# A change to a kernel

A Trainium2 kernel in raw Bass. Each change is traced through the code before it is run; then its result is given, and at the end why.

## The inputs

The reference program's inputs, by name, type and shape:

~~~text
L0_attn_x: float32 [4, 1024, 256]
L0_attn_w_q: float32 [256, 256]
L0_attn_w_k: float32 [256, 64]
L0_attn_w_v: float32 [256, 64]
L0_attn_w_o: float32 [256, 256]
L0_attn_attn_norm_w: float32 [256]
L0_attn_moe_norm_w: float32 [256]
L0_attn_gate_w: float32 [256, 8]
L0_attn_w1: float32 [8, 256, 128]
L0_attn_w3: float32 [8, 256, 128]
L0_attn_w2: float32 [8, 128, 256]
L0_ffn_gate_w: float32 [704, 256]
L0_ffn_up_w: float32 [704, 256]
L0_ffn_down_w: float32 [256, 704]
L0_ffn_gate_s: float32 [704]
L0_ffn_up_s: float32 [704]
L0_ffn_down_s: float32 [256]
~~~

## The kernel

This version passes the check below. Parts that the changes do not touch are left out, as marked.

~~~python
from contextlib import ExitStack
import numpy as np
import concourse.bass as bass
from concourse import mybir
P = 128
F32 = mybir.dt.float32
F32R = mybir.dt.float32r
BF16 = mybir.dt.bfloat16
ALU = mybir.AluOpType
ACT = mybir.ActivationFunctionType
AX_X = mybir.AxisListType.X
B, L, D = 4, 1024, 256
NH, NKV, HD = 16, 4, 16
NE, INTER = 8, 128
FI = 704
EPS = 1e-5
SCALE = HD ** -0.5
ROPE_BASE = 10000.0
TILES = L // P
CH = 512
CHUNKS = L // CH
CT = CH // P
KD = D // P
FM = -(-FI // P)
FIP = FM * P
GH = NH // NKV
QK = (NH + NKV) * HD
QKV = QK + NKV * HD
NEG = -1e30
TERMS = [(0, 0), (0, 1), (1, 0), (1, 1), (0, 2), (2, 0)]
SROWS = len(TERMS) * HD
MROWS = 3
QH = NH // 2
VW = 32
# ... lines 35 to 59 left out
    plan, todo = todo[:LEAD], todo[LEAD:]
# ... lines 61 to 65 left out
        before = GROUPS[turn_of(g, c) - 1] if (g, c) != (0, 0) else None
# ... lines 67 to 81 left out
LEAD = 41
# ... lines 83 to 85 left out
SLOTS = 5
NORM_JOBS = 4
# ... lines 88 to 97 left out
BESIDE_EXPERTS = {
# ... lines 99 to 102 left out
    (4, "a"): [("hmt", 1, 0), ("hmt_lo", 1, 0)], (4, "b"): [("hmt", 1, 1), ("hmt_lo", 1, 1)], (5, "b"): [("lg", 1)],
# ... lines 104 to 117 stand in the diff
        if s[0] == "score":
# ... lines 119 to 130 left out
    def __init__(self, sem, per, base=0):
        self.sem, self.per, self.base = sem, per, base
    def at(self, b, k):
        return b * self.per + (k + self.base)
def build(nc, x, w_q, w_k, w_v, w_o, attn_w, moe_w, gate_w, w1, w3, w2,
          fg_w, fu_w, fd_w, fg_s, fu_s, fd_s, cos2, sin2, out):
    plan = attention_plan()
    units = [smax_units(c) for c in range(CHUNKS)]
    order = {}
    for step in plan:
        order[step] = sum(1 for s in order if s[0] == step[0])
    N_MAX, N_STEP = sum(1 for s in plan if s[0] == "max"), sum(1 for s in plan if s[0] == "score")
    N_HALF = NKV * CHUNKS
# ... lines 144 to 150 stand in the diff
    ctx = ExitStack()
    with ctx:
        def sb(name, shape, dt):
            return ctx.enter_context(nc.sbuf_tensor(name, shape, dt))
        def sem(name):
            return ctx.enter_context(nc.semaphore(name))
        def count(name, per, base=0):
            return Count(sem(name), per, base)
        def pair(name, shape):
            return [sb(name + "_hi", shape, F32R), sb(name + "_lo", shape, F32R)]
        wqkv = pair("wqkv", [P, KD, QKV])
# ... lines 162 to 167 left out
        fup = pair("fup", [P, KD, FIP])
# ... lines 169 to 180 left out
        cos_t = sb("cos_t", [P, TILES, HD], F32)
        sin_t = sb("sin_t", [P, TILES, HD], F32)
# ... lines 183 to 189 left out
        ratt = sb("ratt", [P, TILES], F32)
        ptmp = sb("ptmp", [P, 8], F32)
        unread = sb("unread", [P, 2], F32)
        xnT = pair("xnT", [P, KD, L])
        gsil = sb("gsil", [P, TILES, D], F32)
        vt = sb("vt", [P, TILES, NKV, VW], F32)
# ... lines 196 to 208 left out
        def shared(*stages):
# ... lines 210 to 218 left out
            ctx.enter_context(nc.sbuf_tensor("hold_" + stages[0][0][0], [P, max(sizes)], mybir.dt.uint8))
# ... lines 220 to 225 left out
        ((pexp,), (xn, sgf, hd_hi, hd_lo), (_, gu_hi, gu_lo)) = shared(
            [("pexp", [P, 4, 2, CH], F32)],
            [("xn", [P, CT, D], F32), ("sgf", [P, 2, CH], F32),
             ("hd_hi", [P, 2, CH], F32R), ("hd_lo", [P, 2, CH], F32R)],
            [("below_gu", [P, CT, D], F32), ("gu_hi", [P, 3, CH], F32R), ("gu_lo", [P, 3, CH], F32R)])
# ... lines 231 to 233 left out
        ((ao, ot), (qk, ra, rb, rr)) = shared(
            [("ao", [P, TILES, D], F32), ("ot", [P, 2, CH], F32)],
            [("qk", [P, 4, QK], F32), ("ra", [P, 2, QK], F32), ("rb", [P, 2, QK], F32),
             ("rr", [P, 2, 3, P], F32)])
# ... lines 238 to 240 left out
        ps_spare = ctx.enter_context(nc.psum_tensor("ps_spare", [P, 2, 512], F32))
        ps_main = ctx.enter_context(nc.psum_tensor("ps_main", [P, 4, 512], F32))
        ps_acc = ctx.enter_context(nc.psum_tensor("ps_acc", [P, 2, 512], F32))
# ... lines 244 to 246 left out
        small_in = sem("small_in")
# ... lines 248 to 251 left out
        w_lo_done = sem("w_lo_done")
# ... lines 253 to 258 left out
        ratt_done = count("ratt_done", CHUNKS, CHUNKS)
        xt_ps = count("xt_ps", NORM_JOBS, NORM_JOBS)
        xhi_done = count("xhi_done", NORM_JOBS, NORM_JOBS)
        xlo_done = count("xlo_done", NORM_JOBS, NORM_JOBS)
        qkv_ps = count("qkv_ps", TILES)
        qkv_out = count("qkv_out", TILES)
        ra_done = count("ra_done", TILES)
        rb_done = count("rb_done", TILES)
        rope_done = count("rope_done", TILES)
# ... lines 268 to 270 left out
        parts_ps = count("parts_ps", TILES)
# ... lines 272 to 274 left out
        fu_ps = count("fu_ps", CHUNKS * FM)
# ... lines 276 to 282 left out
        gmul_done = count("gmul_done", 2 * CHUNKS, 1)
# ... lines 284 to 333 left out
        staged = [
            ("wqkv", wqkv, KD * QKV, "norm_a"),
            ("fgate", fgate, KD * FIP, None),
            ("fup", fup, KD * FIP, None),
            ("fdown", fdown, FM * D, None),
            ("wo", wo, KD * D, None),
# ... lines 340 to 364 left out
        def split_views(name, half, src):
            if name == "wqkv":
                return [(o, i, norm_a[:, k:k + 1]) for o, i, k in turned(half, src)]
            if name in ("wgate", "wg1", "wu3"):
                n = src.shape[1] // KD
                return [(flat(half)[:, k * n:(k + 1) * n], src[:, k * n:(k + 1) * n], norm_m[:, k:k + 1])
                        for k in range(KD)]
            return [(flat(half), src, None)]
# ... lines 373 to 378 stand in the diff
            if c:
                return ps_spare[:, 1, :]
            if kind in ("lt", "ct"):
# ... lines 382 to 390 left out
        def _(sp):
# ... lines 392 to 400 left out
            def small():
                sp.dma_start(cos_t[:, :, :], cos2.rearrange("(t p) n -> p t n", p=P)).then_inc(small_in, 16)
                sp.dma_start(down_s[:, :], fd_s.rearrange("(k p) -> p k", p=P),
                             allow_slow_non_contiguous=True).then_inc(small_in, 16)
                sp.dma_start(sin_t[:, :, :], sin2.rearrange("(t p) n -> p t n", p=P)).then_inc(small_in, 16)
# ... lines 406 to 496 left out
            sp.wait_ge(out_sem.sem, out_sem.at(B, 0))
        @block.gpsimd
        def _(pool):
# ... lines 500 to 507 left out
            def link(ins):
                n[0] += 1
                ins.then_inc(pchain0, 1)
# ... lines 511 to 515 left out
            def factors(b, c, link):
                t = slice(c * CT, (c + 1) * CT)
                wait_apart(pool, st_done.sem, st_done.at(b, c + 1))
                link(nc.gpsimd.tensor_scalar(ptmp[:, 0:CT], mv[:, t, 1], EPS, None, ALU.add))
                link(nc.gpsimd.tensor_tensor(rstd[:, t], ptmp[:, 0:CT], half_neg[:, 0:CT], ALU.pow))
                link(nc.gpsimd.tensor_tensor(nmr[:, t], mv[:, t, 0], rstd[:, t], ALU.mult))
                nc.gpsimd.tensor_scalar(nmr[:, t], nmr[:, t], -1.0, None, ALU.mult).then_inc(rstd_done.sem, 1)
                link(nc.gpsimd.tensor_tensor(ptmp[:, 4:8], rstd[:, t], rstd[:, t], ALU.mult))
                link(nc.gpsimd.tensor_tensor(ptmp[:, 4:8], ptmp[:, 4:8], mv[:, t, 1], ALU.mult))
                link(nc.gpsimd.tensor_scalar(ptmp[:, 4:8], ptmp[:, 4:8], EPS, None, ALU.add))
                nc.gpsimd.tensor_tensor(ratt[:, t], ptmp[:, 4:8], half_neg[:, 0:CT], ALU.pow)\
                    .then_inc(ratt_done.sem, 1)
            for c in range(CHUNKS):
                factors(-1, c, link)
            nc.gpsimd.memset(identb[:, :], 0.0).then_inc(out_sem.sem, 1)
            nc.gpsimd.memset(causal[:, :], 0.0).then_inc(fin_done.sem, 1)
            nc.gpsimd.memset(vt[:, :, :, :], 1.0).then_inc(gmul_done.sem, 1)
            nc.gpsimd.memset(cT[:, :, :], 0.0)
            link(nc.gpsimd.memset(pick[:, :, :], 0.0))
            nc.gpsimd.affine_select(out=identb[:, :], in_=identb[:, :], compare_op=ALU.not_equal, fill=1.0, base=0,
                                    pattern=[[-1, P]], channel_multiplier=1)
            nc.gpsimd.affine_select(out=causal[:, :], in_=causal[:, :], compare_op=ALU.is_ge, fill=NEG,
                                    base=CH - P, pattern=[[-1, CH]], channel_multiplier=1)
            for part in range(3):
                link(nc.gpsimd.affine_select(out=pick[:, :, :], in_=pick[:, :, :], compare_op=ALU.not_equal, fill=1.0,
# ... lines 541 to 562 stand in the diff
                            c, = at
                            pool.wait_ge(st2_done.sem, st2_done.at(b, c + 1))
                            link(nc.gpsimd.tensor_tensor(ptmp2[:, c, :], mv2[:, c, :, 0], mv2[:, c, :, 0], ALU.mult))
                            link(nc.gpsimd.tensor_tensor(ptmp2[:, c, :], ptmp2[:, c, :], mv2[:, c, :, 1], ALU.add))
                            link(nc.gpsimd.tensor_scalar(ptmp2[:, c, :], ptmp2[:, c, :], EPS, None, ALU.add))
                            nc.gpsimd.tensor_tensor(r2[:, c, :], ptmp2[:, c, :], half_neg[:, 0:CT], ALU.pow)\
# ... lines 569 to 574 stand in the diff
                    _, g, c, _ = s
# ... lines 576 to 588 left out
                def ones_below_k():
# ... lines 590 to 607 stand in the diff
                    if j >= 2:
# ... lines 609 to 615 stand in the diff
                    pool_side([s])
# ... lines 617 to 624 left out
                for n in range(N_EX):
# ... lines 626 to 628 left out
                        pool.wait_ge(md_ps.sem, md_ps.at(b, n - 2))
# ... lines 630 to 644 stand in the diff
                act.wait_ge(w_in[n % SLOTS], landed(name))
# ... lines 646 to 675 stand in the diff
                                         ps_spare[:, 1, 0:3 * P].rearrange("p (a t) -> p a t", a=3), ACT.Copy)\
                        .then_inc(phi_done.sem, 1)
                def part_mid(i):
                    act.wait_ge(pr_done.sem, pr_done.at(b, i + 1))
                    nc.scalar.activation(qkT[:, 3:6, i * P:(i + 1) * P], rr[:, i % 2, :, :], ACT.Copy)\
                        .then_inc(pmid_done.sem, 1)
                def ffn_tail(c):
# ... lines 683 to 685 left out
                    for k in range(KD):
                        last = nc.scalar.activation(gsT[:, k, c * CH:(c + 1) * CH], ps_acc[:, k, :], ACT.Silu,
# ... lines 688 to 703 stand in the diff
                    if j >= 2:
# ... lines 705 to 720 stand in the diff
                    for kind, *at in steps:
                        if kind == "ao":
                            c, k = at
                            act.wait_ge(aot_ps.sem, aot_ps.at(b, c * KD + k + 1))
                            if c:
                                act.wait_ge(wo_ps.sem, wo_ps.at(b, 2 * c))
                            nc.scalar.activation(aoT[0][:, k, :], side("ao", c, k), ACT.Copy)\
                                .then_inc(aohi_done.sem, 1)
                        elif kind == "hmt":
                            c, k = at
                            act.wait_ge(hmt_ps.sem, hmt_ps.at(b, c * KD + k + 1))
                            nc.scalar.activation(hmT[0][:, k, c * CH:(c + 1) * CH], side("hmt", c, k),
                                                 ACT.Copy).then_inc(hmhi_done.sem, 1)
                        elif kind == "lg":
                            c, = at
                            act.wait_ge(lg_ps.sem, lg_ps.at(b, c + 1))
                            nc.scalar.activation(lgT[:, c, :], side("lg", c)[0:NE, :], ACT.Copy)\
                                .then_inc(lg_out.sem, 1)
                        elif kind == "e":
                            c, = at
                            act.wait_ge(d_done.sem, d_done.at(b, c + 1))
                            nc.scalar.activation(rs[:, 5, :], rs[:, 4, :], ACT.Exp).then_inc(e_done.sem, 1)
                        elif kind == "ct_out":
                            c, = at
                            act.wait_ge(ct_ps.sem, ct_ps.at(b, c + 1))
                            nc.scalar.activation(cT[0:3 * NE, c, :],
# ... lines 747 to 753 stand in the diff
                        _, g, c, kt = s
                        q0 = max(0, kt - c * CT) * P
                        w = CH - q0
                        for pr in range(2):
# ... lines 758 to 761 left out
                            nc.scalar.activation(pexp[:, n % 4, :, 0:w], ps_main[:, 2 * pr:2 * pr + 2, 0:w], ACT.Exp,
                                                 scale=SCALE).then_inc(exp_done.sem, 1)
                    if s[0] == "value" and s[3] == (s[2] + 1) * CT - 1:
# ... lines 765 to 769 left out
                        nc.scalar.activation(ot[:, h % 2, :], ps_acc[:, h % 2, :], ACT.Copy).then_inc(ot_done.sem, 1)
                for n in range(N_EX):
# ... lines 772 to 774 left out
                    nc.scalar.activation(sgm[:, n % 2, :], ps_main[:, n % 2, :], ACT.Silu).then_inc(msil_done.sem, 1)
                    act_side(BESIDE_EXPERTS.get((n, "a"), []))
                    act.wait_ge(mh_done.sem, mh_done.at(b, n + 1))
                    if n >= 3:
# ... lines 779 to 784 stand in the diff
        def _(dve):
            def stats(c, src, got, link):
# ... lines 787 to 793 left out
            def normalise(b, c, src=xr):
# ... lines 795 to 797 left out
                for t in range(CT):
# ... lines 799 to 809 stand in the diff
                linked[0] += 1
                ins.then_inc(dchain0, 1)
                wait(dve, dchain0, linked[0])
            def low(n):
                name, halves, cols, _ = staged[n]
                src = stage_w[:, n % SLOTS, 0:cols]
                dve.wait_ge(w_hi_done, n + 1)
                for (o, i, factor), (hi, _, _) in zip(split_views(name, halves[1], src), split_views(name, halves[0], src)):
                    if factor is None:
                        last = nc.vector.tensor_tensor(o, i, hi.bitcast(F32), ALU.subtract)
                    else:
                        last = nc.vector.scalar_tensor_tensor(out=o, in0=i, scalar=factor, in1=hi.bitcast(F32),
                                                              op0=ALU.mult, op1=ALU.subtract)
                last.then_inc(w_lo_done, 1)
# ... lines 824 to 827 left out
            stats(1, gsil, first_x, link)
# ... lines 829 to 840 stand in the diff
                    dve.wait_ge(w_lo_done, 4)
                    for m, t in enumerate((fgate, fup, fdown)):
                        last = nc.vector.tensor_reduce(low_max[:, m:m + 1], flat(t[1]).bitcast(F32), AX_X, ALU.max,
                                                       apply_absolute_value=True)
# ... lines 845 to 854 stand in the diff
                def link(ins, wait=None):
                    k[0] += 1
                    ins.then_inc(dchain, 1)
                    if wait:
                        wait(dve, dchain, b * DCHAIN + k[0])
                    else:
# ... lines 861 to 885 stand in the diff
                        dve.wait_ge(parts_out.sem, parts_out.at(b, i - 1))
                    nc.vector.tensor_tensor(rr[:, i % 2, :, :], ps_spare[:, 1, 0:3 * P].rearrange("p (a t) -> p a t", a=3),
                                            qkT[:, 0:3, i * P:(i + 1) * P], ALU.subtract).then_inc(pr_done.sem, 1)
                def part_low(i):
                    dve.wait_ge(pmid_done.sem, pmid_done.at(b, i + 1))
                    t = slice(i * P, (i + 1) * P)
                    nc.vector.tensor_tensor(qkT[:, 6:9, t], rr[:, i % 2, :, :], qkT[:, 3:6, t], ALU.subtract)\
                        .then_inc(parts_out.sem, 1)
                def spare_step(s):
                    if s[0] == "max":
# ... lines 896 to 900 left out
                        dst = mxa[:, g % 2, j0:j0 + nj, qt] if k0 == 0 else mxb[:, g % 2, j0:j0 + nj, qt - CT]
# ... lines 902 to 923 left out
                    elif s[0] == "turn":
                        _, g, c = s
                        dve.wait_ge(max_ps.sem, max_ps.at(b, spare[s] + 1))
                        src = ps_spare[:, bank_of(s), :].rearrange("p (t j e) -> p t j e", t=CT, j=GH)
# ... lines 928 to 930 left out
                        for t in range(CT):
                            o = ao[:, c * CT + t, g * GH * HD:(g + 1) * GH * HD].rearrange("p (j e) -> p j e", j=GH)
                            last = nc.vector.tensor_tensor(
                                o, src[:, t, :, 0:HD],
# ... lines 935 to 947 stand in the diff
                    dve.wait_ge(fsil_done.sem, fsil_done.at(b, j + 1))
# ... lines 949 to 958 stand in the diff
                def route(c, part):
# ... lines 960 to 995 left out
                def add_moe(c):
                    dve.wait_ge(md_ps.sem, md_ps.at(b, (c + 1) * NE))
                    for u in range(2):
                        i = c * CT + 2 * u
                        v = x1[:, i:i + 2, :].rearrange("p t d -> p (t d)")
                        last = nc.vector.tensor_tensor(v, v, ps_acc[:, u, :], ALU.add)
# ... lines 1002 to 1014 left out
                def dve_side(steps):
                    for kind, *at in steps:
# ... lines 1017 to 1050 left out
                        elif kind == "stats":
                            stats(at[0], xr, lambda t: got_x(TILES + t), link)
# ... lines 1053 to 1059 stand in the diff
                            finish(*at)
                def residual_x(c, u):
                    i = c * CT + 2 * u
                    for n in (i, i + 1):
                        got_x(n)
                        nc.vector.tensor_scalar(x1[:, n, :], xr[:, n % 4, :], rstd[:, n:n + 1], nmr[:, n:n + 1],
                                                ALU.mult, ALU.add).then_inc(x_used.sem, 1)
                def residual(c, u):
# ... lines 1068 to 1071 left out
                    nc.vector.tensor_tensor(v, v, side("wo", c, u), ALU.add).then_inc(x1_done.sem, 1)
# ... lines 1073 to 1104 left out
        def _(pe):
            def three(out_ap, a, bb, a_sel, b_sel, ks, first=True, last=True, without=None):
                passes = {None: ((0, 0), (0, 1), (1, 0)), "a": ((0, 0), (0, 1)), "b": ((0, 0), (1, 0))}[without]
                todo = [(k, x, y) for k in ks for x, y in passes]
                for n, (k, x, y) in enumerate(todo):
# ... lines 1110 to 1141 stand in the diff
                    last.then_inc(parts_ps.sem, 1)
# ... lines 1143 to 1149 left out
                def spare_step(s):
                    if s[0] == "max":
# ... lines 1152 to 1167 left out
                        ins.then_inc(max_ps.sem, 1)
# ... lines 1169 to 1186 left out
                def pe_side(steps):
                    for kind, *at in steps:
# ... lines 1189 to 1212 left out
                        elif kind == "hmt":
# ... lines 1214 to 1223 left out
                            ins.then_inc(hmt_ps.sem, 1)
                        elif kind == "lg":
                            c, = at
                            pe.wait_ge(hmlo_done.sem, hmlo_done.at(b, (c + 1) * KD))
                            three(side("lg", c)[0:NE, :], wgate, hmT, lambda a, k: a[:, k, :],
                                  lambda a, k: a[:, k, c * CH:(c + 1) * CH], range(KD)).then_inc(lg_ps.sem, 1)
                        elif kind == "lt":
# ... lines 1231 to 1234 left out
                            for t in range(CT):
                                ins = nc.tensor.transpose(side("lt", c)[:, t * NE:(t + 1) * NE],
                                                          lgT[:, c, t * P:(t + 1) * P], ident[0:NE, 0:NE])
                            ins.then_inc(lt_ps.sem, 1)
                        elif kind == "last":
                            spare_step(last_turn)
                        elif kind == "ct":
# ... lines 1242 to 1244 left out
                            for t in range(CT):
                                ins = nc.tensor.transpose(o[:, t * P:(t + 1) * P],
                                                          cpart[:, t, :, :].rearrange("p a e -> p (a e)"), identb[:, :])
# ... lines 1248 to 1260 stand in the diff
                                pe.wait_ge(mu_used.sem, mu_used.at(b, N_EX - 1 + u))
                            else:
                                pe.wait_ge(xlo_done.sem, xlo_done.at(b, NORM_JOBS - 1 + u))
                            for t in range(2):
                                i = c * CT + 2 * u + t
                                for k in range(KD):
                                    ins = nc.tensor.transpose(gate_bank(c, u)[:, (t * KD + k) * P:(t * KD + k + 1) * P],
                                                              gsT[:, k, i * P:(i + 1) * P], ident[:, :])
                            ins.then_inc(gt_ps.sem, 1)
                def down(j, between):
                    c, m = divmod(j, FM)
                    pe.wait_ge(flo_done.sem, flo_done.at(b, j + 1))
                    if m == 0:
                        if c == 0:
                            pe.wait_ge(moe_added.sem, moe_added.at(b, 0))
# ... lines 1276 to 1289 stand in the diff
                    w_of = lambda t, k: t[:, k, m * P:(m + 1) * P]
                    if j >= 2:
# ... lines 1292 to 1315 stand in the diff
                        _, g, c, kt, pr = s
                        q0 = max(c * CH, kt * P)
# ... lines 1318 to 1328 left out
                        for j in range(2):
                            ins = nc.tensor.matmul(ps_main[:, 2 * pr + j, 0:w],
# ... lines 1331 to 1333 left out
                        ins.then_inc(st_ps.sem, 1)
# ... lines 1335 to 1388 left out
                def down2(n):
# ... lines 1390 to 1395 left out
                    for t in range(CT):
                        ins = three(ps_acc[:, t // 2, t % 2 * D:(t % 2 + 1) * D], gu, wd2,
                                    lambda a, k: a[:, n % 3, t * P:(t + 1) * P], lambda a, k: a[:, e, :], [0],
                                    first=(e == 0 and t % 2 == 0), last=(e == NE - 1))
                    ins.then_inc(md_ps.sem, 1)
                for n in range(N_EX):
# ... lines 1402 to 1410 left out
                    if n == NE:
                        pe_side(BESIDE_EXPERTS.get((n, "a"), []))
                        gate(n + 1)
# ... lines 1414 to 1419 stand in the diff
            low_halves = pe.value_load(flag[:, :].bitcast(mybir.dt.int32))
# ... lines 1421 to 1457 left out
~~~

## The check

Each version is built for the chip and then run in the instruction-level simulator with its race detector on. The run must end, and the outputs must be finite and agree with the reference within bounds. A version can fail by a data race, a semaphore race, a deadlock, NaN or inf, wrong values, a read of memory that it has not written, or a refusal by the build. The simulator fills memory that was never written with NaN and refuses most reads of bytes that still belong to an earlier tile.

## Change 1, to the kernel above

~~~diff
--- before.py
+++ after.py
@@ -104,14 +104,17 @@
     (6, "a"): [("lt", 1), ("route", 1, 0)], (6, "b"): [("route", 1, 1), ("e", 1)], (7, "a"): [("route", 1, 2)],
     (7, "b"): [("route", 1, 3)], (8, "a"): [("ct", 1), ("ct_out", 1)],
     (8, "b"): [("stats", 0)], (9, "b"): [("add", 0), ("norm", 0)], (10, "b"): [("stats", 1), ("xt", 0)],
-    (11, "b"): [("xt", 1)], (12, "b"): [("norm", 1)], (13, "b"): [("xt", 2)], (14, "a"): [("finish", 0, 0)],
-    (14, "b"): [("xt", 3)], (15, "a"): [("finish", 0, 1)],
+    (11, "b"): [("xt", 1)], (12, "b"): [("norm", 1), ("qkv", 0)], (13, "a"): [("qkv", 1)], (13, "b"): [("xt", 2)],
+    (14, "a"): [("finish", 0, 0), ("rope", 0)], (14, "b"): [("xt", 3)], (15, "a"): [("finish", 0, 1)],
+    (15, "b"): [("qkv", 2)],
 }
-EARLY_FROM, EARLY = 6, 6
+BEHIND_EXPERTS = [("qkv", 3)]
+EARLY_FROM, EARLY = 4, 5
+AHEAD = 4
 def early_steps(plan, j):
     lead = [s for s in plan if s[0] != "score"][:next(n for n, s in enumerate(plan) if s[0] == "score")]
     part = lead[EARLY * (j - EARLY_FROM):EARLY * (j - EARLY_FROM + 1)] if j >= EARLY_FROM else []
-    return part[:2], part[2:]
+    return part
 def micro_steps(steps):
     main, side, out = [], [], []
     for s in steps:
@@ -144,7 +147,7 @@
     spare = {s: n for n, s in enumerate(s for s in plan if s[0] in ("max", "mrow", "turn"))}
     N_SPARE = len(spare)
     early = [early_steps(plan, j) for j in range(CHUNKS * FM)]
-    late = plan[sum(len(a) + len(b) for a, b in early):-1]
+    late = plan[sum(len(e) for e in early):-1]
     last_turn = plan[-1]
     def bank_of(s):
         return 1 if s == last_turn else spare[s] % 2
@@ -373,6 +376,10 @@
         def blocks(t):
             return (t[:, 0:NH * HD].rearrange("p (a r h) -> p a r h", a=2, r=HD),
                     t[:, NH * HD:QK].rearrange("p (a r h) -> p a r h", a=1, r=HD))
+        def qkv_bank(i):
+            return ps_spare[:, 1 if i < AHEAD else 0, :]
+        def norm_bank(b, q):
+            return ps_spare[:, 1, :] if b >= 0 else ps_spare[:, q, :] if q < KD else ps_acc[:, q - KD, :]
         def gate_bank(c, u):
             return ps_main[:, 2 + u, :] if c else ps_spare[:, 1, :]
         def side(kind, c, n=0):
@@ -541,22 +548,24 @@
                                              base=-part * NE, pattern=[[-1, NE], [0, P]], channel_multiplier=1))
             nc.gpsimd.iota(ramp[:, :, :], pattern=[[0, CT], [-1, NE]], base=NE, channel_multiplier=0,
                            allow_small_or_imprecise_dtypes=True).then_inc(consts, 1)
+            def rope(b, i):
+                pool.wait_ge(qkv_out.sem, qkv_out.at(b, i + 1))
+                if i >= 2:
+                    pool.wait_ge(rope_done.sem, rope_done.at(b, i - 1))
+                cos = cos_t[:, i, :].rearrange("p (a r h) -> p a r h", a=1, h=1)
+                for o, s in zip(blocks(ra[:, i % 2, :]), blocks(qk[:, i % 4, :])):
+                    last = nc.gpsimd.tensor_tensor(o, s, cos.to_broadcast(list(o.shape)), ALU.mult)
+                last.then_inc(ra_done.sem, 1)
+            pool.wait_ge(small_in, 16 * 7)
+            for i in range(AHEAD):
+                rope(0, i)
             pool.wait_ge(w_lo_done, len(staged))
-            pool.wait_ge(small_in, 16 * 7)
             def body(b):
                 k = [0]
                 def link(ins):
                     k[0] += 1
                     ins.then_inc(pchain, 1)
                     wait_apart(pool, pchain, b * PCHAIN + k[0])
-                def rope(i):
-                    pool.wait_ge(qkv_out.sem, qkv_out.at(b, i + 1))
-                    if i >= 2:
-                        pool.wait_ge(rope_done.sem, rope_done.at(b, i - 1))
-                    cos = cos_t[:, i, :].rearrange("p (a r h) -> p a r h", a=1, h=1)
-                    for o, s in zip(blocks(ra[:, i % 2, :]), blocks(qk[:, i % 4, :])):
-                        last = nc.gpsimd.tensor_tensor(o, s, cos.to_broadcast(list(o.shape)), ALU.mult)
-                    last.then_inc(ra_done.sem, 1)
                 def pool_side(steps):
                     for kind, *at in steps:
                         if kind == "r2":
@@ -569,6 +578,8 @@
                                 .then_inc(r2_done.sem, 1)
                         elif kind == "stats":
                             factors(b, at[0], link)
+                        elif kind == "qkv" and b + 1 < B:
+                            rope(b + 1, at[0])
                 def max_parts(s):
                     if s[0] != "max" or s[3] != len(units[s[2]]) - 1:
                         return
@@ -590,18 +601,16 @@
                     pool.wait_ge(w_lo_done, len(staged))
                     pool.wait_ge(flo_done.sem, flo_done.at(b, TILES))
                     ready = sum(s[0] == "max" and s[3] == len(units[s[2]]) - 1 for j in range(TILES)
-                                for s in early[j][0] + early[j][1])
+                                for s in early[j])
                     if ready:
                         pool.wait_ge(mpart_done.sem, mpart_done.at(b, ready))
                     pool.wait_ge(ra_done.sem, ra_done.at(b, TILES))
                     nc.gpsimd.memset(ks[SROWS:SROWS + MROWS, :, :], -1.0).then_inc(ones_done, 1)
                     pool.wait_ge(ones_done, 1)
-                rope(0)
-                rope(1)
                 for j in range(CHUNKS * FM):
-                    for i in (2 * j + 2, 2 * j + 3):
+                    for i in (2 * j + AHEAD, 2 * j + AHEAD + 1):
                         if i < TILES:
-                            rope(i)
+                            rope(b, i)
                     if b == 0 and j == TILES:
                         ones_below_k()
                     pool.wait_ge(fhi_done.sem, fhi_done.at(b, j + 1))
@@ -609,7 +618,7 @@
                         pool.wait_ge(fd_ps.sem, fd_ps.at(b, j - 1))
                     nc.gpsimd.tensor_tensor(hd_lo[:, j % 2, :], sgf[:, j % 2, :], hd_hi[:, j % 2, :].bitcast(F32),
                                             ALU.subtract).then_inc(flo_done.sem, 1)
-                    for s in early[j][0] + early[j][1]:
+                    for s in early[j]:
                         max_parts(s)
                 for s in late:
                     max_parts(s)
@@ -630,15 +639,16 @@
                     nc.gpsimd.tensor_tensor(gu_lo[:, n % 3, :], sgm[:, n % 2, :], gu_hi[:, n % 3, :].bitcast(F32),
                                             ALU.subtract).then_inc(mlo_done.sem, 1)
                     pool_side(BESIDE_EXPERTS.get((n, "b"), []))
+                pool_side(BEHIND_EXPERTS)
                 assert k[0] == PCHAIN, k[0]
             for b in range(B):
                 body(b)
         @block.scalar
         def _(act):
-            def take_norm(b, q, bank):
+            def take_norm(b, q):
                 c, k = divmod(q, KD)
                 act.wait_ge(xt_ps.sem, xt_ps.at(b, q + 1))
-                nc.scalar.activation(xnT[0][:, k, c * CH:(c + 1) * CH], ps_spare[:, bank, :], ACT.Copy)\
+                nc.scalar.activation(xnT[0][:, k, c * CH:(c + 1) * CH], norm_bank(b, q), ACT.Copy)\
                     .then_inc(xhi_done.sem, 1)
             def high(n):
                 name, halves, cols, _ = staged[n]
@@ -646,30 +656,36 @@
                 for o, i, factor in split_views(name, halves[0], stage_w[:, n % SLOTS, 0:cols]):
                     last = nc.scalar.activation(o, i, ACT.Copy, scale=1.0 if factor is None else factor)
                 last.then_inc(w_hi_done, 1)
+            def take_qkv(b, i):
+                act.wait_ge(qkv_ps.sem, qkv_ps.at(b, i + 1))
+                if i >= 4:
+                    act.wait_ge(parts_ps.sem, parts_ps.at(b, i - 3))
+                if i % CT == 0:
+                    act.wait_ge(ratt_done.sem, ratt_done.at(b, i // CT + 1 - CHUNKS))
+                nc.scalar.activation(qk[:, i % 4, :], qkv_bank(i)[:, 0:QK], ACT.Copy, scale=ratt[:, i:i + 1])
+                nc.scalar.activation(vt[:, i, :, 0:HD],
+                                     qkv_bank(i)[:, QK:QKV].rearrange("p (h e) -> p h e", e=HD),
+                                     ACT.Copy, scale=ratt[:, i:i + 1]).then_inc(qkv_out.sem, 1)
             act.wait_ge(norm_in, 16 * 2)
             high(0)
-            take_norm(-1, 0, 0)
-            take_norm(-1, 1, 1)
+            take_norm(-1, 0)
+            take_norm(-1, 1)
             high(1)
-            take_norm(-1, 2, 0)
-            take_norm(-1, 3, 1)
-            for n in range(2, len(staged)):
+            take_qkv(0, 0)
+            take_norm(-1, 2)
+            take_norm(-1, 3)
+            high(2)
+            take_qkv(0, 1)
+            high(3)
+            take_qkv(0, 2)
+            take_qkv(0, 3)
+            for n in range(4, len(staged)):
                 high(n)
             act.wait_ge(small_in, 16 * 7)
             act.wait_ge(consts, 3)
             def preload(n, function):
                 nc.scalar.activation(unread[:, n:n + 1], half_neg[:, 0:1], function)
             def body(b):
-                def take_qkv(i):
-                    act.wait_ge(qkv_ps.sem, qkv_ps.at(b, i + 1))
-                    if i >= 4:
-                        act.wait_ge(parts_ps.sem, parts_ps.at(b, i - 3))
-                    if i == 0:
-                        act.wait_ge(ratt_done.sem, ratt_done.at(b, 0))
-                    nc.scalar.activation(qk[:, i % 4, :], ps_spare[:, 0, 0:QK], ACT.Copy, scale=ratt[:, i:i + 1])
-                    nc.scalar.activation(vt[:, i, :, 0:HD],
-                                         ps_spare[:, 0, QK:QKV].rearrange("p (h e) -> p h e", e=HD),
-                                         ACT.Copy, scale=ratt[:, i:i + 1]).then_inc(qkv_out.sem, 1)
                 def part_hi(i):
                     act.wait_ge(parts_ps.sem, parts_ps.at(b, i + 1))
                     nc.scalar.activation(qkT[:, 0:3, i * P:(i + 1) * P],
@@ -688,16 +704,14 @@
                                                     scale=down_s[:, k:k + 1])
                     last.then_inc(gsil_done.sem, 1)
                 preload(0, ACT.Silu)
-                take_qkv(0)
-                take_qkv(1)
                 for j in range(CHUNKS * FM):
                     c, m = divmod(j, FM)
-                    if 1 <= j <= TILES // 2:
-                        part_hi(2 * j - 2)
-                    if 2 * j + 2 < TILES:
-                        take_qkv(2 * j + 2)
-                    if 1 <= j <= TILES // 2:
-                        part_mid(2 * j - 2)
+                    if 2 * j < TILES:
+                        part_hi(2 * j)
+                    if 2 * j + AHEAD < TILES:
+                        take_qkv(b, 2 * j + AHEAD)
+                    if 2 * j < TILES:
+                        part_mid(2 * j)
                     if c and m == 1:
                         ffn_tail(c - 1)
                     act.wait_ge(fg_ps.sem, fg_ps.at(b, j + 1))
@@ -705,16 +719,16 @@
                         act.wait_ge(flo_done.sem, flo_done.at(b, j - 1))
                     nc.scalar.activation(sgf[:, j % 2, :], ps_main[:, j % 2, :], ACT.Silu, scale=scale_g[:, m:m + 1])\
                         .then_inc(fsil_done.sem, 1)
-                    if 1 <= j <= TILES // 2:
-                        part_hi(2 * j - 1)
-                    if 2 * j + 3 < TILES:
-                        take_qkv(2 * j + 3)
+                    if 2 * j < TILES:
+                        part_hi(2 * j + 1)
+                    if 2 * j + AHEAD < TILES:
+                        take_qkv(b, 2 * j + AHEAD + 1)
                     act.wait_ge(fh_done.sem, fh_done.at(b, j + 1))
                     if j >= 2:
                         act.wait_ge(fd_ps.sem, fd_ps.at(b, j - 1))
                     nc.scalar.activation(hd_hi[:, j % 2, :], sgf[:, j % 2, :], ACT.Copy).then_inc(fhi_done.sem, 1)
-                    if 1 <= j <= TILES // 2:
-                        part_mid(2 * j - 1)
+                    if 2 * j < TILES:
+                        part_mid(2 * j + 1)
                 ffn_tail(CHUNKS - 1)
                 preload(1, ACT.Exp)
                 def act_side(steps):
@@ -747,7 +761,9 @@
                                                  side("ct", c)[0:3 * NE, :].bitcast(BF16)[:, 0:CH], ACT.Copy)\
                                 .then_inc(ct_done.sem, 1)
                         elif kind == "xt":
-                            take_norm(b, at[0], 1)
+                            take_norm(b, at[0])
+                        elif kind == "qkv" and b + 1 < B:
+                            take_qkv(b + 1, at[0])
                 for s in late:
                     act_side([s])
                     if s[0] == "score":
@@ -779,6 +795,7 @@
                         act.wait_ge(md_ps.sem, md_ps.at(b, n - 2))
                     nc.scalar.activation(gu_hi[:, n % 3, :], sgm[:, n % 2, :], ACT.Copy).then_inc(mhi_done.sem, 1)
                     act_side(BESIDE_EXPERTS.get((n, "b"), []))
+                act_side(BEHIND_EXPERTS)
             for b in range(B):
                 body(b)
         @block.vector
@@ -799,11 +816,30 @@
                     i = c * CT + t
                     nc.vector.tensor_scalar(xn[:, t, :], src[:, t, :], rstd[:, i:i + 1], nmr[:, i:i + 1],
                                             ALU.mult, ALU.add).then_inc(x_used.sem, 1)
-            def norm_low(b, q, bank):
+            def rope(b, i):
+                pair = ((i, 0), (i + 1, 1))
+                if i:
+                    dve.wait_ge(rope_done.sem, rope_done.at(b, i))
+                for n, s in pair:
+                    sn = sin_t[:, n, :].rearrange("p (a e two h) -> p a e two h", a=1, two=2, h=1)
+                    dve.wait_ge(qkv_out.sem, qkv_out.at(b, n + 1))
+                    for dst, src in zip(blocks(rb[:, s, :]), blocks(qk[:, n % 4, :])):
+                        dst, src = (v.rearrange("p a (e two) h -> p a e two h", two=2) for v in (dst, src))
+                        for o in range(2):
+                            d = dst[:, :, :, o, :]
+                            last = nc.vector.tensor_tensor(d, src[:, :, :, 1 - o, :],
+                                                           sn[:, :, :, o, :].to_broadcast(list(d.shape)), ALU.mult)
+                    last.then_inc(rb_done.sem, 1)
+                for n, s in pair:
+                    dve.wait_ge(ra_done.sem, ra_done.at(b, n + 1))
+                    dve.wait_ge(rb_done.sem, rb_done.at(b, n + 1))
+                    nc.vector.tensor_tensor(qk[:, n % 4, :], ra[:, s, :], rb[:, s, :], ALU.add)\
+                        .then_inc(rope_done.sem, 1)
+            def norm_low(b, q):
                 c, k = divmod(q, KD)
                 t = slice(c * CH, (c + 1) * CH)
                 dve.wait_ge(xhi_done.sem, xhi_done.at(b, q + 1))
-                nc.vector.tensor_tensor(xnT[1][:, k, t], ps_spare[:, bank, :], xnT[0][:, k, t].bitcast(F32),
+                nc.vector.tensor_tensor(xnT[1][:, k, t], norm_bank(b, q), xnT[0][:, k, t].bitcast(F32),
                                         ALU.subtract).then_inc(xlo_done.sem, 1)
             linked = [0]
             def link(ins, wait):
@@ -829,12 +865,12 @@
             dve.wait_ge(norm_in, 16 * 2)
             normalise(-1, 0)
             low(0)
-            norm_low(-1, 0, 0)
-            norm_low(-1, 1, 1)
+            norm_low(-1, 0)
+            norm_low(-1, 1)
             normalise(-1, 1, gsil)
             low(1)
-            norm_low(-1, 2, 0)
-            norm_low(-1, 3, 1)
+            norm_low(-1, 2)
+            norm_low(-1, 3)
             for n in range(2, len(staged)):
                 low(n)
                 if n == 3:
@@ -845,10 +881,11 @@
                     last.then_inc(ffn_low_max, 1)
                     dve.wait_ge(ffn_low_max, 1)
                     nc.vector.reduce_max(low_max[:, 3:4], low_max[:, 0:3], AX_X).then_inc(ffn_low_max, 1)
+                    dve.wait_ge(small_in, 16 * 7)
+                    rope(0, 0)
                 elif n == 6:
                     dve.wait_ge(low_max_in, 16)
                     nc.vector.reduce_max(flag[:, :], low_row, AX_X).then_inc(low_flag, 1)
-            dve.wait_ge(small_in, 16 * 7)
             dve.wait_ge(consts, 3)
             def body(b):
                 k = [0]
@@ -861,25 +898,6 @@
                         dve.wait_ge(dchain, b * DCHAIN + k[0])
                 def got_x(n):
                     dve.wait_ge(x_in[n % 4].sem, x_in[n % 4].at(b, 16 * (n // 4 + 1)))
-                def rope(i):
-                    pair = ((i, 0), (i + 1, 1))
-                    if i:
-                        dve.wait_ge(rope_done.sem, rope_done.at(b, i))
-                    for n, s in pair:
-                        sn = sin_t[:, n, :].rearrange("p (a e two h) -> p a e two h", a=1, two=2, h=1)
-                        dve.wait_ge(qkv_out.sem, qkv_out.at(b, n + 1))
-                        for dst, src in zip(blocks(rb[:, s, :]), blocks(qk[:, n % 4, :])):
-                            dst, src = (v.rearrange("p a (e two) h -> p a e two h", two=2) for v in (dst, src))
-                            for o in range(2):
-                                d = dst[:, :, :, o, :]
-                                last = nc.vector.tensor_tensor(d, src[:, :, :, 1 - o, :],
-                                                               sn[:, :, :, o, :].to_broadcast(list(d.shape)), ALU.mult)
-                        last.then_inc(rb_done.sem, 1)
-                    for n, s in pair:
-                        dve.wait_ge(ra_done.sem, ra_done.at(b, n + 1))
-                        dve.wait_ge(rb_done.sem, rb_done.at(b, n + 1))
-                        nc.vector.tensor_tensor(qk[:, n % 4, :], ra[:, s, :], rb[:, s, :], ALU.add)\
-                            .then_inc(rope_done.sem, 1)
                 def part_rest(i):
                     dve.wait_ge(phi_done.sem, phi_done.at(b, i + 1))
                     if i >= 2:
@@ -935,13 +953,13 @@
                                 rden[:, t, :].rearrange("p (j a) -> p j a", a=1).to_broadcast([P, GH, HD]), ALU.mult)
                         last.then_inc(max_used.sem, 1)
                 for j in range(CHUNKS * FM):
+                    if 2 * j < TILES:
+                        part_rest(2 * j)
                     if 1 <= j <= TILES // 2:
-                        part_rest(2 * j - 2)
-                    if 2 <= j <= TILES // 2 + 1:
-                        part_low(2 * j - 3)
-                    if 2 * j < TILES:
-                        rope(2 * j)
-                    for s in early[j][0]:
+                        part_low(2 * j - 1)
+                    if 2 * j + 2 < TILES:
+                        rope(b, 2 * j + 2)
+                    for s in early[j][:2]:
                         spare_step(s)
                     m = j % FM
                     dve.wait_ge(fu_ps.sem, fu_ps.at(b, j + 1))
@@ -949,10 +967,10 @@
                     nc.vector.scalar_tensor_tensor(out=sgf[:, j % 2, :], in0=ps_main[:, 2 + j % 2, :],
                                                    scalar=scale_u[:, m:m + 1], in1=sgf[:, j % 2, :],
                                                    op0=ALU.mult, op1=ALU.mult).then_inc(fh_done.sem, 1)
-                    if 1 <= j <= TILES // 2:
-                        part_low(2 * j - 2)
-                        part_rest(2 * j - 1)
-                    for s in early[j][1]:
+                    if 2 * j < TILES:
+                        part_low(2 * j)
+                        part_rest(2 * j + 1)
+                    for s in early[j][2:]:
                         spare_step(s)
                 def wide(v):
                     return v.rearrange("p (t a) -> p t a", a=1).to_broadcast([P, CT, NE])
@@ -1053,7 +1071,9 @@
                         elif kind == "norm":
                             normalise(b, at[0])
                         elif kind == "xt":
-                            norm_low(b, at[0], 1)
+                            norm_low(b, at[0])
+                        elif kind == "rope" and b + 1 < B:
+                            rope(b + 1, at[0])
                         elif kind == "add":
                             add_moe(at[0])
                         elif kind == "finish":
@@ -1110,32 +1130,40 @@
                     ins = nc.tensor.matmul(out_ap, a_sel(a[x], k), b_sel(bb[y], k), start=first and n == 0,
                                            stop=last and n == len(todo) - 1, skip_group_check=True)
                 return ins
-            def turn_norm(b, q, bank):
+            def turn_norm(b, q):
                 c, k = divmod(q, KD)
                 pe.wait_ge(x_used.sem, x_used.at(b, TILES + (c + 1) * CT))
                 for t in range(CT):
-                    last = nc.tensor.transpose(ps_spare[:, bank, t * P:(t + 1) * P], xn[:, t, k * P:(k + 1) * P],
+                    last = nc.tensor.transpose(norm_bank(b, q)[:, t * P:(t + 1) * P], xn[:, t, k * P:(k + 1) * P],
                                                ident[:, :])
                 last.then_inc(xt_ps.sem, 1)
+            def project(b, i):
+                if i == 0:
+                    pe.wait_ge(xlo_done.sem, xlo_done.at(b, KD - NORM_JOBS))
+                else:
+                    pe.wait_ge(qkv_out.sem, qkv_out.at(b, i))
+                if i == CT:
+                    pe.wait_ge(xlo_done.sem, xlo_done.at(b, 0))
+                three(qkv_bank(i)[:, 0:QKV], xnT, wqkv, lambda t, k: t[:, k, i * P:(i + 1) * P],
+                      lambda t, k: t[:, k, :], range(KD)).then_inc(qkv_ps.sem, 1)
             pe.wait_ge(consts, 2)
-            for q in range(NORM_JOBS):
-                if q >= 2:
-                    pe.wait_ge(xlo_done.sem, q - 1)
-                turn_norm(-1, q, q % 2)
+            for q in range(KD):
+                turn_norm(-1, q)
+            pe.wait_ge(w_lo_done, 1)
+            project(0, 0)
+            for q in range(KD, NORM_JOBS):
+                turn_norm(-1, q)
+            for i in range(1, AHEAD):
+                project(0, i)
             pe.wait_ge(consts, 3)
             pe.wait_ge(w_lo_done, 4)
             def body(b, whole):
-                def project(i):
-                    if i == 0:
-                        pe.wait_ge(xlo_done.sem, xlo_done.at(b, 0))
-                    else:
-                        pe.wait_ge(qkv_out.sem, qkv_out.at(b, i))
-                    three(ps_spare[:, 0, 0:QKV], xnT, wqkv, lambda t, k: t[:, k, i * P:(i + 1) * P],
-                          lambda t, k: t[:, k, :], range(KD)).then_inc(qkv_ps.sem, 1)
                 def turn_parts(i):
                     pe.wait_ge(rope_done.sem, rope_done.at(b, i + 1))
                     if i:
                         pe.wait_ge(pr_done.sem, pr_done.at(b, i))
+                    else:
+                        pe.wait_ge(qkv_out.sem, qkv_out.at(b, AHEAD))
                     for n, at in enumerate((0, P, QK - P)):
                         last = nc.tensor.transpose(ps_spare[:, 1, n * P:(n + 1) * P], qk[:, i % 4, at:at + P],
                                                    ident[:, :])
@@ -1248,13 +1276,19 @@
                             ins.then_inc(ct_ps.sem, 1)
                         elif kind == "xt":
                             q, = at
-                            if q:
+                            if q == KD and b + 1 < B:
+                                pe.wait_ge(qkv_out.sem, qkv_out.at(b + 1, 2))
+                            elif q:
                                 pe.wait_ge(xlo_done.sem, xlo_done.at(b, q))
                             else:
                                 pe.wait_ge(ct_done.sem, ct_done.at(b, CHUNKS))
                             if q == NORM_JOBS - 1:
                                 pe.wait_ge(gmul_done.sem, gmul_done.at(b, 1))
-                            turn_norm(b, q, 1)
+                            turn_norm(b, q)
+                        elif kind == "qkv" and b + 1 < B:
+                            if at[0] == 2:
+                                pe.wait_ge(gmul_done.sem, gmul_done.at(b, 2))
+                            project(b + 1, at[0])
                         elif kind == "finish":
                             c, u = at
                             if c:
@@ -1276,14 +1310,14 @@
                         else:
                             pe.wait_ge(gsil_done.sem, gsil_done.at(b, c))
                     for k in range(KD):
-                        for s in between[2 * k:2 * k + 2] if k < KD - 1 else between[2 * k:]:
+                        for s in between[k:k + 1]:
                             spare_step(s)
                         ins = three(ps_acc[:, k, :], fdown, hd, lambda a, _: a[:, m, k * P:(k + 1) * P],
                                     lambda a, _: a[:, j % 2, :], [0], first=(m == 0), last=(m == FM - 1),
                                     without="a" if whole else None)
                     ins.then_inc(fd_ps.sem, 1)
-                project(0)
-                project(1)
+                    for s in between[KD:]:
+                        spare_step(s)
                 for j in range(CHUNKS * FM):
                     c, m = divmod(j, FM)
                     x_of = lambda t, k: t[:, k, c * CH:(c + 1) * CH]
@@ -1292,24 +1326,28 @@
                         pe.wait_ge(fsil_done.sem, fsil_done.at(b, j - 1))
                     three(ps_main[:, j % 2, :], fgate, xnT, w_of, x_of, range(KD),
                           without="a" if whole else None).then_inc(fg_ps.sem, 1)
-                    if 1 <= j <= TILES // 2:
-                        turn_parts(2 * j - 2)
-                    if 2 * j + 2 < TILES:
-                        project(2 * j + 2)
-                    for s in early[j][0]:
+                    if 2 * j < TILES:
+                        turn_parts(2 * j)
+                    if 2 * j + AHEAD < TILES:
+                        project(b, 2 * j + AHEAD)
+                    for s in early[j][:1]:
                         spare_step(s)
                     if j == 0:
                         pe.wait_ge(gmul_done.sem, gmul_done.at(b, 0))
                     elif j >= 2:
                         pe.wait_ge(fh_done.sem, fh_done.at(b, j - 1))
-                    three(ps_main[:, 2 + j % 2, :], fup, xnT, w_of, x_of, range(KD),
-                          without="a" if whole else None).then_inc(fu_ps.sem, 1)
-                    if 1 <= j <= TILES // 2:
-                        turn_parts(2 * j - 1)
-                    if 2 * j + 3 < TILES:
-                        project(2 * j + 3)
+                    for k in range(KD):
+                        for s in early[j][1:2] if k else []:
+                            spare_step(s)
+                        ins = three(ps_main[:, 2 + j % 2, :], fup, xnT, w_of, x_of, [k], first=(k == 0),
+                                    last=(k == KD - 1), without="a" if whole else None)
+                    ins.then_inc(fu_ps.sem, 1)
+                    if 2 * j < TILES:
+                        turn_parts(2 * j + 1)
+                    if 2 * j + AHEAD < TILES:
+                        project(b, 2 * j + AHEAD + 1)
                     if j:
-                        down(j - 1, early[j][1])
+                        down(j - 1, early[j][2:])
                 down(CHUNKS * FM - 1, [])
                 for s in [m for seg in segments(late) for m in micro_steps(seg)]:
                     if s[0] == "score":
@@ -1414,6 +1452,7 @@
                         weights(n)
                     pe_side(BESIDE_EXPERTS.get((n, "b"), []))
                 down2(N_EX - 2)
+                pe_side(BEHIND_EXPERTS)
                 pe_side([("finish", CHUNKS - 1, u) for u in range(2)])
                 down2(N_EX - 1)
             pe.wait_ge(low_flag, 1)
~~~

### Trace

1. Hunks in order.
- Schedule: `("qkv",0..2)` and `("rope",0)` join `BESIDE_EXPERTS`; `BEHIND_EXPERTS` holds `("qkv",3)`; `EARLY_FROM, EARLY = 4, 5`; `AHEAD = 4`; `early_steps` returns one list, and `late` is cut to match.
- `qkv_bank(i)`: `ps_spare` bank 1 for i<4, else bank 0. `norm_bank`: bank 1 for b>=0; for b=-1, `ps_spare` 0 and 1, then `ps_acc` 0 and 1.
- GpSimd: `rope(b,i)` is hoisted; `rope(0,0..3)` runs before the body, and the next batch's runs beside the experts.
- ScalarE: `take_qkv(b,i)` is hoisted, writing `qk` and `vt` and reading `ratt`. Tiles 0..3 of batch 0 now sit among the `high(n)` calls.
- VectorE: `rope(b,i)` is hoisted; `rope(0,0)` runs after `low(3)`; `part_rest`/`part_low` come one trip earlier.
- TensorE: `project(b,i)` is hoisted; tiles 0..3 are projected in the prologue, or beside the previous batch's experts. The fup product is split by k, and `between` is redistributed.

2. Bank 1 beside the experts, b=0. `xt 1` waits `xlo_done` 5. `project(1,0)` waits `xlo_done.at(1,-2)` = 4-2+4 = 6, which is the second `norm_low` of this batch, so both readers are finished. `project(1,1)` waits `qkv_out` 9. `xt 2` has q == KD and waits `qkv_out.at(1,2)` = 10. `finish 0,0` waits `xlo_done.at(0,3)` = 7. `xt 3` waits 7 and `gmul_done.at(0,1)` = 2. `finish 0,1` waits `xlo_done` 8. `qkv 2` waits `gmul_done.at(0,2)` = 3, then `qkv_out` 10; `qkv 3` waits 11. Every handoff of the bank has its reader's semaphore in front.

3. Entry into the next body: `turn_parts(0)` writes bank 1 after `qkv_out.at(b, AHEAD)`, the reader of tile 3. `project(b,4)` writes bank 0 after `qkv_out.at(b,4)` and `xlo_done.at(b,0)`. That second wait also covers xnT columns 512 and up. Later turns wait `pr_done.at(b,i)`. For the last batch, `b + 1 < B` removes qkv and rope on all four engines, and `xt 2` takes the branch `elif q` with `xlo_done.at(b,2)`.

4. `ratt`: `take_qkv(b,i)` waits `ratt_done.at(b, i//4+1-2)`. For b=0, i=0 that is 1; for i=4 it is 2. For b=1 the values are 3 and 4. `factors(-1,0)` gives 1, `factors(-1,1)` gives 2, and `factors(0,0)` at (8,"b") gives 3. The sums agree.

5. Shared bytes: `ao` (8192 B) and `ot` (4096 B) lie under `qk` (5120), `ra` (2560), `rb` (2560) and `rr` (3072). Could `qk` of batch 1 overwrite `ao` still being read? ScalarE writes it after `qkv_ps`, incremented by a matmul issued at n=12, after the `ao` transposes of the attention. The Trainium skill's TensorE page says matmuls complete in program order, so those readers have ended. `ra` and `rb` writers wait `qkv_out`.

6. Prologue progress. PE does norms 0 and 1, waits `w_lo_done` 1 and `xlo_done` 2, then runs `project(0,0)`. ACT does high(0), norms 0 and 1, high(1), `take_qkv(0,0)`. DVE does low(0), norm_low 0 and 1, normalise of chunk 1, low(1), norm_low 2 and 3. PE's norms 2 and 3 go to `ps_acc`, not to bank 1. No cycle shows. Pool's `rope(0,2)` waits `rope_done` 1 from DVE's `rope(0,0)` after low(3), which itself needs `ra_done` 1 and `qkv_out` 2, both available. DVE now waits `small_in` 112 at n=3. Where `small()` is issued among the weight loads is left out, so its place cannot be checked.

7. Moved writer in the prologue: `take_qkv(0,0)` writes `vt[:, 0, :, 0:HD]`. Who else writes `vt`? Pool: `nc.gpsimd.memset(vt[:, :, :, :], 1.0).then_inc(gmul_done.sem, 1)`, covering all 8*4*32 floats per partition, including those 16 columns per head. In the old order ACT passed `act.wait_ge(consts, 3)` before any `take_qkv`. The third increment is on the iota, issued after the memset. Now four takes stand above that wait.

8. Does another wait put the memset before ACT's write? ACT waits, in order: `norm_in` (DMA), `w_in` (DMA), `xt_ps` 1 and 2, `w_in`, `qkv_ps` 1, `ratt_done` 1.
- `ratt_done` 1 comes from `factors(-1,0)`, issued before the memset.
- `xt_ps`: PE waits `consts` 2 and `x_used`. Between `def factors` and the iota every Pool line is printed, and only the iota increments `consts`, so the first two increments precede `factors`.
- `x_used` leads to DVE's normalise of chunk 0, which consumes chunk 0's Pool factors.
- `qkv_ps` 1: PE waits `w_lo_done` 1 and `xlo_done` 2, from DVE's low(0) and norm_low 0 and 1, in turn fed by ACT's high(0) and norms 0 and 1. None needs Pool beyond its factors.
- `gmul_done.at(0,0)` = 1, the memset's own semaphore, is awaited only by PE at j == 0, long after.

9. So nothing on the printed path orders Pool's memset against ACT's first `vt` write. The memset comes after `factors(-1,1)`, which waits for chunk 1's statistics, and the `identb` and `causal` memsets. If it lands later than ACT's write, tile 0's values become 1.0. The unordered overlap itself is on the same SBUF bytes, write against write. `take_qkv(0,1)` to `(0,3)` add no wait on a later Pool instruction before writing either: Pool's first `ra_done` comes after the memset but ACT does not wait on it.

10. Remaining places. `parts_ps` guards `qk` slots only for i >= 4; batch 1's slots 0..3 follow PE's much earlier turns of batch 0. DVE ropes 2, 4, 6 at j = 0, 1, 2 follow `rope_done` 2, 4, 6; the Pool ropes 4 and 5 at j=0 wait `rope_done` 3 and 4, which DVE's rope(b,2) gives. `turn_parts(2)` at j=1 has `rope_done` 3 by then. Splitting fup keeps `start` at k=0 and `stop` at k=1, in its own bank. Early steps now begin at j=4; their exact inputs are in left-out lines.

11. Weighing: the bank chains and counters hold across batches. The `vt` initialisation lost the wait that ordered it, in batch 0, before any body starts. That is met first and depends on no hidden line in Pool's printed stretch. The place of `small()` is the only other open point. The forecast is a data race on `vt` between the GpSimd memset and the ScalarE copy of tile 0.

Verdict before the run: it fails with a data race (chance of passing: 13 in 100).

### Result

The version failed with a data race.

~~~text
RaceCondition: Single-core race (core 0)
WRITE(vt) without proper synchronization with prior op WRITE(vt) which is Pool instruction #32, but this WRITE is only synchronized with Pool instructions through #21.
Prior Instruction I-604 :  PL Memset out=[dt.float32@vt_set:[[1024, 128], [1, 1024]]] mode=Const constant=1065353216  update:S[gmul_done]++1
Current Instruction I-2068 : ACT Activation out=[dt.float32@vt_set:[[1024, 128], [32, 4], [1, 16]]] in=[dt.float32@ps_spare_set+832:[[1024, 128], [1, 64]], 0, dt.float32@ratt_set:[[8, 128], [1, 1]], 0] func=ActivationFunctionType.Copy  update:S[qkv_out]++1
  F
~~~

## Trying a fix

Steps 7 to 9 found this. Pool's I-604 is the `vt` memset, instruction #32; ACT's I-2068 is the copy in `take_qkv(0, 0)`, synchronized only through Pool #21. A wait on `gmul_done` at 1 before that take supplies the order and covers all four early takes.

~~~diff
--- before.py
+++ after.py
@@ -672,4 +672,5 @@
             take_norm(-1, 1)
             high(1)
+            act.wait_ge(gmul_done.sem, gmul_done.at(0, 0))
             take_qkv(0, 0)
             take_norm(-1, 2)
~~~

`gmul_done.at(0, 0)` is 1, and the `vt` memset gives that first increment; the later ones belong to the body, behind this wait. Pool reaches the memset after the two `factors(-1, c)` calls, whose statistics need no take, so no cycle shows. No space or count changes. The risks are a fault that the race hid, chiefly the unseen place of `small()` against VectorE's earlier wait on `small_in`, and the left-out attention lines. They leave passing likely but not sure. Chance of passing: 77 in 100.

The patched version passed the check.

The run confirms that the added wait closes the race and that nothing it hid fails in the simulator; the patched version was not run on a chip. The patch cures the fault. It gives up a little overlap: the `qk` copy and the ACT work behind it also wait for the memset, which stands behind both `factors` calls. A wait between the two copies of that take would hold back less; that was not run. That the statistics need no take rests partly on left-out lines.

## Why change 1 failed

The rule is on the Trainium skill's architecture page: engines are ordered only by semaphores, and unsynchronised access to the same memory is a real hazard. Before the change, `act.wait_ge(consts, 3)` stood before any take, and its third increment is on the iota after the memset. A chip is exposed too: a memset landing late would turn tile 0's V values into 1.0. Whether its timing would show that was not run.

The trace in hindsight. The trace reached the real cause. Steps 7 to 9 decided it, and they hold. For the later takes, `take_norm(-1, 2)` waits for `xt_ps` 3, which likely leads through DVE's normalise of chunk 1 to `factors(-1, 1)`, still short of the memset.

Step 11 overstates one thing: it calls the place of `small()` the only other open point, though step 10 had left another. Recounted: `xlo_done` 5, 6, 7, 8; `qkv_out` 9, 10, 11; `gmul_done` 2 and 3; `ratt_done` 1 to 4; and the shared byte sizes.

Step 6 left open where `small()` is issued, and step 10 the inputs of the early steps, both on left-out lines. The patched version keeps those parts and passed, so in the simulator neither deadlocks nor races. No second fault was named.

To carry over. When work moves from a body into a prologue, above a general wait such as `consts` 3, list every buffer it reads or writes and find each earlier conflicting access to those bytes on another engine, an initialising memset included. Then trace whether any wait still in front reaches that access's completion, rather than only that of an earlier instruction on its queue.
